# A change to a kernel

A Trainium2 kernel in raw Bass. Each change is traced through the code before it is run; then its result is given, and at the end why.

## The inputs

From the reference program:

~~~python
kernel_name = 'mk_cond_resid_d2_seqx_r4_0ec575'
~~~

The reference program's inputs, by name, type and shape:

~~~text
x: float32 [64, 64, 1024]
itok_B_8_3872: int32 [64]
itok_B_0_7: int32 [64]
L0_cond_log_dt: float32 [64]
L0_cond_C: float32 [64, 64, 2]
L0_cond_log_A_real: float32 [64, 64]
L0_cond_A_imag: float32 [64, 64]
L0_cond_D: float32 [64]
L1_cond_W: float32 [1024, 1024]
L1_cond_Wr: float32 [8, 1024]
L1_cond_A: float32 [8, 16, 1024]
L1_cond_B: float32 [8, 1024, 16]
~~~

## The kernel

This version passes the check below. Parts that the changes do not touch are left out, as marked.

~~~python
import math
from contextlib import ExitStack
from functools import partial
import concourse.bass as bass
from concourse import mybir
F32 = mybir.dt.float32
F32R = mybir.dt.float32r
I32 = mybir.dt.int32
U32 = mybir.dt.uint32
ALU = mybir.AluOpType
ACT = mybir.ActivationFunctionType
P = 128
SEQS, HEADS, LEN = 64, 64, 1024
MODES = 64
CH = LEN // P
# ... lines 16 to 26 left out
POWERS = SPAN + 1
CARRIED = CH - 1
EVENS, ODDS = slice(0, CARRIED, 2), slice(1, CARRIED - 1, 2)
KPITCH = 2 * P
DUO = 4
DUOS = HEADS // DUO
SQUARE, HALF = 32, LEN // 2
MAGIC = 1.5 * 2.0 ** 23
LN2_HI, LN2_LO = 0.693359375, -2.12194440054690583e-4
TWO_PI = 6.283185
def cond_resid_kernel(nc, x, lengths, languages, log_dt, C, log_A_real, A_imag, D, W, Wr, A, B, out):
# ... lines 38 to 40 left out
    with ExitStack() as ctx:
# ... lines 42 to 56 left out
        xt = [sb(f"xt{s}", [P, CH, P]) for s in range(2)]
        u_hi = [sb(f"u_hi{s}", [P, CH, P], F32R) for s in range(2)]
        u_lo = [sb(f"u_lo{s}", [P, CH, P], F32R) for s in range(2)]
# ... lines 60 to 65 left out
        state = sb("state", [P, 2, CARRIED, SEQS])
        swapped = sb("swapped", [P, 2, CARRIED - 1, SEQS])
        s_hi = sb("s_hi", [P, 2, CARRIED, SEQS], F32R)
        s_lo = sb("s_lo", [P, 2, CARRIED, SEQS], F32R)
# ... lines 70 to 77 left out
        warm = sb("warm", [P, 1])
        ratio = sb("ratio", [P, 1])
        half_sum = sb("half_sum", [P, 1])
        weight = sb("weight", [P, 2])
# ... lines 82 to 87 left out
        turn = sb("turn", [P, DUO, POWERS])
        angle = sb("angle", [P, DUO, POWERS])
# ... lines 90 to 100 left out
        toe_rows_back = [bass.AP(t[:, :, :].tensor, P - 1, [[2 * P, P], [P, 2], [-1, P]]) for t in toe]
        pick = sb("pick", [P, 2, 2])
        DT_RE, TURNS, CC_RE, CC_IM, A_RE, AA_RE, A_IM, AA_IM = range(8)
        tab = sb("tab", [P, 8, HEADS])
        gen_tab = sb("gen_tab", [P, 4, DUO])
        second_tab = sb("second_tab", [P, 2])
        scan_tab = sb("scan_tab", [P, 4, DUO])
        pos = sb("pos", [P, POWERS])
        phase = sb("phase", [P, 4])
# ... lines 110 to 124 left out
        dt_re, turns = par[:, 0, 0:MODES], par[:, 1, 0:MODES]
# ... lines 126 to 143 left out
        px = pb("px", [P, CH, P])
        pc = pb("pc", [P, 2, CH, SEQS])
        pmg = pb("pmg", [P, 4, 512])
        pm = pmg[:, 0:3, :]
# ... lines 148 to 158 left out
        W_, A_, WR_, B_ = range(4)
# ... lines 160 to 173 left out
        rows_in = [sem(f"rows_in{s}") for s in range(2)]
        toe_in = [sem(f"toe_in{s}") for s in range(2)]
        result_dma = [sem(f"result_dma{s}") for s in range(2)]
        px_full = sem("px_full")
        xt_ready, uhi_ready, ulo_ready = sem("xt_ready"), sem("uhi_ready"), sem("ulo_ready")
# ... lines 179 to 182 left out
        shi_ready, slo_ready = sem("shi_ready"), sem("slo_ready")
# ... lines 184 to 188 left out
        wt_full, whi_ready, wlo_ready = sem("wt_full"), sem("whi_ready"), sem("wlo_ready")
# ... lines 190 to 193 left out
        par_act, par_dve = sem("par_act"), sem("par_dve")
        prm_full, prm_ready = sem("prm_full"), sem("prm_ready")
        far_step, far_waved, far_magged, chunk_ready = sem("far_step"), sem("far_waved"), sem("far_magged"), sem("chunk_ready")
        gen_staged, scan_staged = sem("gen_staged"), sem("scan_staged")
        turn_ready, mag_ready = sem("turn_ready"), sem("mag_ready")
        angle_step, angle_ready = sem("angle_step"), sem("angle_ready")
        sin_ready, z_ready = sem("sin_ready"), sem("z_ready")
# ... lines 201 to 204 left out
        k_ready, k_stored = sem("k_ready"), sem("k_stored")
        pad_stored = sem("pad_stored")
# ... lines 207 to 213 stand in the diff
        SCAN = 8
        SWAPS = 3
        DT_STEPS = 16
        A_STEPS = 24
        CC_STEPS = 48
        @block.sync
        def _(sp):
# ... lines 221 to 224 left out
            def load_rows(b, m):
                i, s = 2 * b + m, m % 2
                for h in range(2):
                    sp.dma_start(rows[s][h * SEQS:(h + 1) * SEQS, :],
                                 bass.AP(x.tensor, (2 * i + h) * LEN, [[HEADS * LEN, SEQS], [1, LEN]])
                                 ).then_inc(rows_in[s], 16)
            def load_blocks(b, m):
                i, s = 2 * b + m, m % 2
                for k in range(P // SQUARE):
                    for d in range(SEQS // SQUARE):
                        sp.dma_start(
                            rows[s][k * SQUARE:(k + 1) * SQUARE, d * HALF:(d + 1) * HALF].rearrange(
                                "p (n l) -> p n l", l=SQUARE),
                            bass.AP(x.tensor, 2 * i * LEN + k * SQUARE + d * (SQUARE * HEADS * LEN),
                                    [[HEADS * LEN, SQUARE], [P, 2 * CH], [1, SQUARE]])
                        ).then_inc(rows_in[s], 16)
# ... lines 241 to 295 left out
            sp.wait_ge(px_full, 1)
# ... lines 297 to 300 left out
            load_rows(0, 1)
# ... lines 302 to 304 left out
            with nc.allow_non_contiguous_dma(reason="four samples"):
                sp.dma_start(bass.AP(kpad_rows.tensor, P, [[KPITCH, DUO], [1, 1]]), k_first[0:DUO, :]
# ... lines 307 to 314 left out
            sp.wait_ge(px_full, 2)
            load_w(5)
            sp.wait_ge(wt_full, w_tile(0) + 1)
            load_w(4)
# ... lines 319 to 325 stand in the diff
            load_blocks(0, 4)
            sp.wait_ge(pm_free, 6)
# ... lines 328 to 338 left out
            def step(b, m, rows_left=True, first=False):
                if rows_left:
                    sp.wait_ge(xt_ready, 2 * b + m + 3)
                    load_blocks(b, m + 4)
                block_powers(b, m + 3, first)
# ... lines 344 to 350 stand in the diff
                for m in range(2):
                    step(b, m)
# ... lines 353 to 360 left out
                    sp.dma_start(bass.AP(out.tensor, (HEADS - 2 + h) * LEN + c0, [[HEADS * LEN, SEQS], [1, c1 - c0]]),
                                 result[1][h * SEQS:(h + 1) * SEQS, c0:c1]).then_inc(result_dma[1], 16)
# ... lines 363 to 368 stand in the diff
            vec.memset(ident[:, :], 0.0).then_inc(consts, 1)
            pool.wait_ge(consts, 1)
            vec.affine_select(out=ident[:, :], in_=ident[:, :], compare_op=ALU.not_equal, fill=1.0,
                              base=0, pattern=[[-1, P]], channel_multiplier=1).then_inc(ident_ready, 1)
            vec.iota(pos[:, :], [[-1, POWERS]], base=SPAN, channel_multiplier=0,
                     allow_small_or_imprecise_dtypes=True).then_inc(consts, 1)
            vec.iota(sample_no[:, :], [[P, CH]], base=0, channel_multiplier=1,
# ... lines 376 to 381 stand in the diff
            vec.tensor_copy(lang_f[:, :], lang_i[:, :]).then_inc(masks, 1)
            pool.wait_ge(masks, 2)
            for c in range(CH):
                ins = vec.tensor_scalar(valid[:, c, :], len_f[:, :], sample_no[:, c:c + 1], 0.0, ALU.subtract, ALU.max)
# ... lines 386 to 408 stand in the diff
                vec.tensor_copy(gen_tab[:, :, :], tab[:, DT_RE:CC_IM + 1, bass.ds(g * DUO, DUO)]
                                ).then_inc(gen_staged, 1)
            def stage_scan(g):
                vec.tensor_copy(scan_tab[:, :, :], tab[:, A_RE:AA_IM + 1, bass.ds(g * DUO, DUO)]
                                ).then_inc(scan_staged, 1)
            def stage_second(g):
                vec.tensor_copy(second_tab[:, :], tab[:, CC_IM, bass.ds(g * DUO + 2, 2)]).then_inc(second_staged, 1)
            pool.wait_ge(scan, SCAN * 2)
            stage_scan(1)
            stage_second(2)
            with pool.Fori(1, LOOPS) as b:
                pool.wait_ge(z2_turned, 2 * b)
                stage_gen(b + 2)
                pool.wait_ge(scan, SCAN * (2 * b + 2))
                stage_scan(b + 1)
                pool.wait_ge(z2_turned, 2 * b + 1)
# ... lines 425 to 439 stand in the diff
                act.wait_ge(wt_full, k + 1)
                turned, hi = tile_views(k, w_hi, bt_hi)
                nc.scalar.activation(hi, turned, ACT.Copy).then_inc(whi_ready, 1)
            def copy_parameters(k, n):
                act.wait_ge(prm_full, n)
                nc.scalar.activation(tab[:, k:k + 2, :], par_psum(k).rearrange("p (k h) -> p k h", k=2), ACT.Copy
                                     ).then_inc(prm_ready, 1)
            def turns_of(g, staged, heads=range(DUO)):
                for h in heads:
                    ins = nc.scalar.activation(turn[:, h, :], pos[:, :], ACT.Identity, bias=phase[:, 0:1],
                                               scale=gen_scalar(TURNS, g, h, staged))
                if heads[-1] == DUO - 1:
                    ins.then_inc(turn_ready, 1)
            def magnitudes(g, staged, reused=False):
                if reused:
                    act.wait_ge(z_ready, g)
                for h in range(DUO):
                    ins = nc.scalar.activation(mag[:, h, :], pos[:, :], ACT.Exp,
                                               scale=gen_scalar(DT_RE, g, h, staged))
                ins.then_inc(mag_ready, 1)
            def waves(g):
                act.wait_ge(angle_ready, g + 1)
                nc.scalar.activation(angle[:, :, :], angle[:, :, :], ACT.Sin, scale=-TWO_PI).then_inc(sin_ready, 1)
            def swap_powers(g, heads=slice(0, DUO)):
                act.wait_ge(z_ready, g + 1)
                for out_half, in_half in (halves, halves[::-1]):
                    ins = nc.scalar.activation(z_swap[out_half, heads, :], Z[in_half, heads, 0:SPAN], ACT.Copy)
                return ins
# ... lines 468 to 479 left out
            def kernel_row(j):
                act.wait_ge(row_full, j + 1)
                nc.scalar.activation(k_row[j][:, :], row_psum[:, j, :], ACT.Copy).then_inc(k_ready, 1)
            def split_rows(b, m, first=False):
                i, s = 2 * b + m, m % 2
                act.wait_ge(px_full, i + 1)
                if not first:
                    act.wait_ge(ylo_ready, i - 1)
                nc.scalar.activation(xt[s][:, :, :], px[:, :, :], ACT.Copy).then_inc(xt_ready, 1)
                if not first:
                    act.wait_ge(conv_done, i - 1)
                nc.scalar.activation(u_hi[s][:, :, :], px[:, :, :], ACT.Copy).then_inc(uhi_ready, 1)
            def split_turned(b, m):
                i, s = 2 * b + m, m % 2
                act.wait_ge(xt_ready, i + 1)
                act.wait_ge(conv_done, i - 1)
                nc.scalar.activation(u_hi[s][:, :, :], xt[s][:, :, :], ACT.Copy).then_inc(uhi_ready, 1)
            def split_toe(b, m, back=toe_back, first=False):
                i, s = 2 * b + m, m % 2
                act.wait_ge(toe_in[s], 16 * (b + m // 2) + 16)
                if not first:
                    act.wait_ge(near_done, i)
                nc.scalar.activation(t_hi[:, :, :], back[s], ACT.Copy).then_inc(thi_ready, 1)
            def split_obs(b, m, first=False):
                i, s = 2 * b + m, m % 2
                act.wait_ge(z_ready, b + m // 2 + 1)
                if not first:
                    act.wait_ge(conv_done, i - 1)
                nc.scalar.activation(zo_hi[s][:, :, :], z_back[s], ACT.Copy, scale=sigma[:, 0:1]
                                     ).then_inc(zhi_ready, 1)
            def split_ctr(b, m):
                act.wait_ge(ct_full, 2 * b + m + 1)
                nc.scalar.activation(c_hi[:, :, :], ct_psum, ACT.Copy).then_inc(chi_ready, 1)
            def split_ct(b, m):
                act.wait_ge(ct_ready, 2 * b + (m - FIRST_BLOCKED + 1))
                nc.scalar.activation(c_hi[:, :, :], ct[:, :, :], ACT.Copy).then_inc(chi_ready, 1)
# ... lines 516 to 519 left out
            def copy_states(b, m, first=False):
                i = 2 * b + m
                act.wait_ge(v_full, i + 1)
                if not first:
                    act.wait_ge(slo_ready, i)
                nc.scalar.activation(state[:, :, EVENS, :], v_psum[:, :, EVENS, :], ACT.Copy).then_inc(evens_ready, 1)
                act.wait_ge(evens_ready, i + 1)
                swap_state(i, slice(0, CARRIED - 1, 2), state).then_inc(v_copied, 1)
            def swap_odd(b, m, n):
                i = 2 * b + m
                act.wait_ge(scan, SCAN * i + 2 * n + 2)
                swap_state(i, slice(2 * n + 1, 2 * n + 2), state).then_inc(swap_ready, 1)
            def split_states(b, m, first=False):
                i = 2 * b + m
                act.wait_ge(scan, SCAN * (i + 1))
                if not first:
                    act.wait_ge(conv_done, i)
                nc.scalar.activation(s_hi[:, :, :, :], state[:, :, :, :], ACT.Copy).then_inc(shi_ready, 1)
            def split_y(b, m):
                s = m % 2
                act.wait_ge(merged, 2 * b + m + 1)
                nc.scalar.activation(y_hi[s][:, :, :], xt[s][:, :, :], ACT.Copy).then_inc(yhi_ready, 1)
            def ratios(b, m):
                act.wait_ge(router, ROUTER * (2 * b + m) + 2)
                nc.scalar.activation(ratio[:, :], top[:, 0:1], ACT.Exp, scale=-1.0, bias=top[:, 1:2]
                                     ).then_inc(ratio_ready, 1)
            def split_gated(b, m):
                act.wait_ge(gt_full, 2 * b + m + 1)
                nc.scalar.activation(gt_hi[:, :], pg[:, 0:P], ACT.Copy).then_inc(gthi_ready, 1)
            def evacuate(b, m, j):
# ... lines 550 to 555 left out
                nc.scalar.activation(result[s][:, c0:c1], pm[:, n, 0:c1 - c0], ACT.Copy).then_inc(pm_free, 1)
# ... lines 557 to 561 left out
                                  result[s][h * SEQS:(h + 1) * SEQS, c0:c1]).then_inc(result_dma[s], 16)
            act.sem_inc(pm_free, 3)
            act.sem_inc(z2_turned, 1)
# ... lines 565 to 591 stand in the diff
            for q in range(2):
                nc.scalar.activation(far_wave[:, q, :, :], far_wave[:, q, :, :], ACT.Sin, scale=-TWO_PI,
                                     bias=phase[:, 2 + q:3 + q]).then_inc(far_waved, 1)
            copy_states(0, 0, first=True)
            weight(1)
            swap_odd(0, 0, 0)
            swap_powers(0, slice(2, 4))
            swap_odd(0, 0, 1)
# ... lines 600 to 617 stand in the diff
            weight(6)
            swap_odd(0, 1, 0)
            waves(1)
            weight(7)
            swap_odd(0, 1, 1)
            magnitudes(1, False, reused=True)
            swap_odd(0, 1, 2)
            weight(8)
            split_states(0, 1)
            weight(9)
            swap_powers(1)
            ratios(0, 0)
# ... lines 630 to 636 stand in the diff
            split_obs(0, 2)
            evacuate(0, 0, 0)
            evacuate(0, 0, 1)
            magnitudes(2, False, reused=True)
            split_obs(0, 3)
# ... lines 642 to 662 stand in the diff
                split_toe(b, m + 1)
                evacuate(b, m - 1, 2)
                if rows_left:
                    if m == 1:
                        split_obs(b, m + 2)
                    split_ct(b, m + 2)
                split_states(b, m + 1)
                if rows_left and m == 0:
                    split_obs(b, m + 2)
                if kernels and m == 1:
                    nc.scalar.activation(warm[:, :], phase[:, 0:1], ACT.Exp)
                ratios(b, m)
                if kernels and m == 0:
                    act.wait_ge(gen_staged, b)
                    turns_of(None, True)
                    magnitudes(None, True)
                if kernels and m == 1:
                    swap_powers(b + 2)
# ... lines 681 to 710 left out
        def _(dve):
            n_par = [0]
            def par_step(ins, behind=0):
                n_par[0] += 1
                ins.then_inc(par_dve, 1)
                dve.wait_ge(par_dve, n_par[0] - behind)
# ... lines 717 to 719 left out
            vec.memset(phase[0:MODES, 0:1], 0.25)
            vec.memset(phase[MODES:P, 0:1], 0.0)
            vec.memset(phase[0:MODES, 1:2], 0.0)
            vec.memset(sigma[0:MODES, :], 1.0)
            vec.memset(sigma[MODES:P, :], -1.0)
            vec.memset(phase[MODES:P, 1:2], 0.25).then_inc(tables, 1)
            dve.wait_ge(tables, 1)
            for h in range(2):
                vec.memset(pick[0:MODES, h, h:h + 1], 1.0)
            vec.tensor_scalar(phase[:, 2:4], phase[:, 0:2], TWO_PI, None, ALU.mult).then_inc(tables, 1)
            def angles(g, more=1):
                dve.wait_ge(turn_ready, g + 1)
                vec.tensor_scalar(angle[:, :, :], turn[:, :, :], MAGIC, None, ALU.add).then_inc(angle_step, 1)
                dve.wait_ge(angle_step, g + 1 + more)
                vec.scalar_tensor_tensor(out=angle[:, :, :], in0=angle[:, :, :], scalar=MAGIC, in1=turn[:, :, :],
                                         op0=ALU.subtract, op1=ALU.subtract).then_inc(angle_ready, 1)
            def powers(g, first=False):
                dve.wait_ge(sin_ready, g + 1)
                dve.wait_ge(mag_ready, g + 1)
                if not first:
                    dve.wait_ge(zlo_ready, 2 * g)
                    dve.wait_ge(z_swapped, g)
                vec.tensor_tensor(Z[:, :, :], angle[:, :, :], mag[:, :, :], ALU.mult).then_inc(z_ready, 1)
            def exact_exp(out, x, n, behind):
                k, q, two_k = ex_k[:, 0:n], ex_q[:, 0:n], ex_2k[:, 0:n]
                yield par_step(vec.tensor_scalar(k, x, 1.0 / math.log(2.0), MAGIC, ALU.mult, ALU.add), behind)
                yield par_step(vec.tensor_scalar(k, k, MAGIC, -126.0, ALU.subtract, ALU.max), behind)
                yield par_step(vec.tensor_scalar(k, k, 127.0, None, ALU.min), behind)
                yield par_step(vec.scalar_tensor_tensor(out=out, in0=k, scalar=-LN2_HI, in1=x,
                                                        op0=ALU.mult, op1=ALU.add), behind)
                yield par_step(vec.scalar_tensor_tensor(out=out, in0=k, scalar=-LN2_LO, in1=out,
                                                        op0=ALU.mult, op1=ALU.add), behind)
# ... lines 752 to 784 left out
            dve.wait_ge(prm_ready, 1)
# ... lines 786 to 789 left out
            ins.then_inc(turn_ready, 1)
            angles(0, more=0)
            dve.wait_ge(par_act, 4)
# ... lines 793 to 809 left out
            powers(0, first=True)
            def far_turns():
                for f in range(2):
                    vec.tensor_scalar(far_turn[:, f, :], tab[:, TURNS, :], float(SPAN << f), None, ALU.mult
                                      ).then_inc(far_step, 1)
            def far_phases():
                dve.wait_ge(far_step, 2)
                for q in range(2):
                    vec.tensor_scalar(far_wave[:, q, :, :], far_turn[:, :, :], phase[:, q:q + 1], MAGIC, ALU.add, ALU.add
                                      ).then_inc(far_step, 1)
                dve.wait_ge(far_step, 4)
                vec.scalar_tensor_tensor(
                    out=far_wave[:, :, :, :].rearrange("p q f h -> p q (f h)"),
                    in0=far_wave[:, :, :, :].rearrange("p q f h -> p q (f h)"), scalar=MAGIC,
                    in1=far_turn[:, :, :].rearrange("p f h -> p (f h)").unsqueeze(1).to_broadcast([P, 2, 2 * HEADS]),
                    op0=ALU.subtract, op1=ALU.subtract).then_inc(far_step, 1)
            def low_weight(k):
                dve.wait_ge(whi_ready, k + 1)
# ... lines 828 to 844 stand in the diff
                    blocks = rows[s][:, d * HALF:(d + 1) * HALF].rearrange("p (h c l) -> p h c l", h=2, l=SQUARE)
                    ins = vec.transpose(turned, blocks)
                ins.then_inc(xt_ready, 1)
            def split_toe(b, m, back=toe_back):
                dve.wait_ge(thi_ready, 2 * b + m + 1)
                vec.tensor_tensor(t_lo[:, :, :], back[m % 2], t_hi[:, :, :].bitcast(F32), ALU.subtract
                                  ).then_inc(tlo_ready, 1)
            def split_obs(b, m):
                s = m % 2
                dve.wait_ge(zhi_ready, 2 * b + m + 1)
                vec.scalar_tensor_tensor(out=zo_lo[s][:, :, :], in0=z_back[s], scalar=sigma[:, 0:1],
                                         in1=zo_hi[s][:, :, :].bitcast(F32), op0=ALU.mult, op1=ALU.subtract
                                         ).then_inc(zlo_ready, 1)
            def split_ctr(b, m, kernel=True):
                i, s = 2 * b + m, m % 2
                dve.wait_ge(chi_ready, i + 1)
                if kernel:
                    vec.reduce_sum(k_col[s][:, :], ct_psum[:, :, 0:MODES], axis=mybir.AxisListType.X).then_inc(k_ready, 1)
                vec.tensor_tensor(c_lo[:, :, :], ct_psum, c_hi[:, :, :].bitcast(F32), ALU.subtract
                                  ).then_inc(clo_ready, 1)
# ... lines 865 to 889 left out
            def turn_first_powers():
                dve.wait_ge(prm_ready, 2)
                dve.wait_ge(z_ready, 1)
# ... lines 893 to 895 left out
            def rotate_first_powers(j):
                if j:
                    dve.wait_ge(z_swapped, 1)
                else:
                    dve.wait_ge(z_half, 2)
                for h in (2 * j, 2 * j + 1):
                    ins = vec.scalar_tensor_tensor(out=Z2[:, h, :], in0=z_swap[:, h, :],
                                                   scalar=gen_scalar(CC_IM, 0, h, False), in1=Z2[:, h, :],
                                                   op0=ALU.mult, op1=ALU.add)
                ins.then_inc((z2_half, z2_ready)[j], 1)
            def scan_states(b, m, staged=True):
                i = 2 * b + m
                start = SCAN * i
                def add(chunks, source, at, name, into=None):
# ... lines 910 to 935 left out
            def split_states(b, m):
                i = 2 * b + m
                dve.wait_ge(shi_ready, i + 1)
                vec.tensor_tensor(s_lo[:, :, :, :], state[:, :, :, :], s_hi[:, :, :, :].bitcast(F32), ALU.subtract
                                  ).then_inc(slo_ready, 1)
            def hold():
                vec.tensor_copy(held[:, :], lang_f[:, :])
            def merge(b, m, behind_conv=hold):
                i, s = 2 * b + m, m % 2
                dve.wait_ge(ulo_ready, i + 1)
                dve.wait_ge(conv_done, i + 1)
                behind_conv()
                for h in range(2):
                    ins = vec.copy_predicated(xt[s][:, :, h * SEQS:(h + 1) * SEQS], valid[:, :, :], pc[:, h, :, :])
                ins.then_inc(merged, 1)
            def split_y(b, m):
                i, s = 2 * b + m, m % 2
                dve.wait_ge(yhi_ready, i + 1)
                vec.tensor_tensor(y_lo[s][:, :, :], xt[s][:, :, :], y_hi[s][:, :, :].bitcast(F32), ALU.subtract
                                  ).then_inc(ylo_ready, 1)
            def route(b, m, behind_logits=hold, behind_top=hold):
# ... lines 957 to 960 left out
                vec.tensor_tensor(logits[:, :], gate[:, L0:L0 + EXPERTS], bias[:, :], ALU.add).then_inc(router, 1)
# ... lines 962 to 973 left out
                vec.reciprocal(weight[:, 0:1], half_sum[:, :]).then_inc(router, 1)
                dve.wait_ge(router, base + 6)
                vec.tensor_tensor(weight[:, 1:2], weight[:, 0:1], ratio[:, :], ALU.mult).then_inc(router, 1)
                vec.tensor_scalar(gate1[:, :], expert_no[:, :], top_no[:, 0:1], weight[:, 0:1],
                                  ALU.is_equal, ALU.mult)
                dve.wait_ge(router, base + 7)
                vec.tensor_scalar(gate2[:, :], expert_no[:, :], top_no[:, 1:2], weight[:, 1:2],
                                  ALU.is_equal, ALU.mult).then_inc(router, 1)
                dve.wait_ge(router, base + 8)
                vec.tensor_tensor(gates[:, :], gate1[:, :], gate2[:, :], ALU.add).then_inc(router, 1)
# ... lines 984 to 987 left out
            def split_gated(b, m):
                dve.wait_ge(gthi_ready, 2 * b + m + 1)
                vec.tensor_tensor(gt_lo[:, :], pg[:, 0:P], gt_hi[:, :].bitcast(F32), ALU.subtract
                                  ).then_inc(gtlo_ready, 1)
# ... lines 992 to 998 stand in the diff
            dve.wait_ge(tables, 2)
            vec.scalar_tensor_tensor(out=k_first[:, :], in0=k_first[:, :], scalar=1.0, in1=d_col[:, :],
                                     op0=ALU.add, op1=ALU.add).then_inc(tables, 1)
# ... lines 1002 to 1004 left out
            for half, q, row in ((halves[0], 0, A_RE), (halves[1], 1, A_RE), (halves[1], 0, A_IM)):
                vec.tensor_tensor(tab[half, row:row + 2, :], far_wave[half, q, :, :], far_mag[half, :, :], ALU.mult)
            vec.scalar_tensor_tensor(out=tab[halves[0], A_IM:A_IM + 2, :], in0=far_wave[halves[0], 1, :, :], scalar=-1.0,
                                     in1=far_mag[halves[0], :, :], op0=ALU.mult, op1=ALU.mult).then_inc(chunk_ready, 1)
            dve.wait_ge(chunk_ready, 1)
            scanning = scan_states(0, 0, staged=False)
            next(scanning)
# ... lines 1012 to 1024 stand in the diff
            merge(0, 0)
            split_y(0, 0)
            low_weight(4)
            low_weight(5)
            scanning = scan_states(0, 1, staged=False)
            next(scanning)
            split_toe(0, 1, toe_rows_back)
            split_obs(0, 1)
            low_weight(6)
            next(scanning)
            low_weight(7)
            next(scanning)
            powers(1)
            next(scanning)
            low_weight(8)
            low_weight(9)
            route(0, 0)
            low_weight(10)
# ... lines 1043 to 1053 stand in the diff
            split_obs(0, 3)
            split_ctr(0, 3)
            next(scanning)
# ... lines 1057 to 1073 stand in the diff
                if rows_left:
                    obs_split = partial(split_obs, b, m + 2)
                    early, late = (obs_split, toe_split) if m else (toe_split, obs_split)
# ... lines 1077 to 1079 left out
                    if kernels and m == 1:
                        powers(b + 2)
                    route(b, m, partial(kernel_column, m + 2), late)
                    turn_rows(b, m + 2)
                else:
                    route(b, m, behind_top=toe_split)
                split_states(b, m + 1)
                if rows_left:
                    split_rows(b, m + 2)
                if kernels and m == 0:
                    angles(b + 2)
                merge(b, m + 1, partial(split_gated, b, m))
# ... lines 1092 to 1096 left out
                if rows_left:
                    dve.wait_ge(scan_staged, b + m // 2 + 1)
                    scanning = scan_states(b, m + 2)
# ... lines 1100 to 1113 left out
        def _(pe):
            pe.wait_ge(ident_ready, 1)
            def turn_weight(k):
                what, place, n = TILE[k]
                loaded, staged = {W_: (w_in[n], w_rows[n]), A_: (a_in, a_rows), WR_: (wr_in, wr_rows),
# ... lines 1119 to 1121 left out
                if before:
                    pe.wait_ge(wlo_ready, before[-1] + 1)
# ... lines 1124 to 1144 left out
            def keep_busy(place, n):
                for _ in range(n):
                    nc.tensor.transpose(place, ident[:, :], ident[:, :])
            def kernel_row(j):
                if j:
                    pe.wait_ge(k_ready, j)
                for h in range(2):
                    ins = nc.tensor.matmul(row_psum[:, j, :], pick[:, h, :], Z2[:, 2 * j + h, :], start=h == 0,
                                           stop=h == 1, skip_group_check=True)
                ins.then_inc(row_full, 1)
# ... lines 1155 to 1159 left out
            def turn_rows(b, m, first=False):
                i, s = 2 * b + m, m % 2
                pe.wait_ge(rows_in[s], 32 * (b + m // 2 + 1))
                if not first:
                    pe.wait_ge(v_copied, i)
                    pe.wait_ge(scan, SCAN * (i - 1) + 1)
                for c in range(CH):
                    ins = nc.tensor.transpose(px[:, c, :], rows[s][:, c * P:(c + 1) * P], ident[:, :])
                ins.then_inc(px_full, 1)
# ... lines 1169 to 1174 left out
            def convolve(b, m, first=False):
                i, s = 2 * b + m, m % 2
                pe.wait_ge(uhi_ready, i + 1)
                pe.wait_ge(ulo_ready, i + 1)
# ... lines 1179 to 1189 left out
                pe.wait_ge(shi_ready, i + 1)
                pe.wait_ge(slo_ready, i + 1)
# ... lines 1192 to 1195 left out
            def control(b, m, alone=False):
# ... lines 1197 to 1200 left out
                pe.wait_ge(uhi_ready, i + 1)
                pe.wait_ge(ulo_ready, i + 1)
# ... lines 1203 to 1221 left out
            def project(b, m, j, c0=0, c1=CH):
# ... lines 1223 to 1234 left out
            def turn_gates(b, m, tables_split=None):
                pe.wait_ge(gated_ready, 2 * b + m + 1)
                if tables_split is not None:
# ... lines 1238 to 1248 left out
            pe.wait_ge(par_dve, A_STEPS)
            turn_parameters(0)
            turn_rows(0, 0, first=True)
            turn_weight(0)
            turn_weight(1)
# ... lines 1254 to 1260 stand in the diff
            pe.wait_ge(tables, 2)
            kernel_row(0)
            pe.wait_ge(xt_ready, 1)
            control(0, 0)
# ... lines 1265 to 1276 stand in the diff
            control(0, 1)
            wait_y(0, 0)
            pe.wait_ge(wlo_ready, 4)
            project(0, 0, 0, 0, 3)
            turn_weight(6)
            project(0, 0, 0, 3, 6)
            turn_weight(7)
            project(0, 0, 0, 6, 8)
# ... lines 1285 to 1287 left out
            pe.wait_ge(wlo_ready, w_tile(2) + 1)
            project(0, 0, 1, 0, 4)
            turn_weight(9)
            project(0, 0, 1, 4, 8)
            turn_weight(10)
            pe.wait_ge(wlo_ready, 10)
            convolve(0, 1)
            turn_gates(0, 0, 2)
            pe.wait_ge(wlo_ready, WTILES)
            turn_rows(0, 2)
            project(0, 0, 2, 0, 4)
# ... lines 1299 to 1301 left out
            project(0, 0, 2, 4, 7)
            add_loras(0, 0)
            project(0, 0, 2, 7, 8)
            add_lora(BANK_ORDER[2])
            control(0, 2)
# ... lines 1307 to 1320 stand in the diff
                project(b, m, 0)
                project(b, m, 1)
                turn_gates(b, m)
                convolve(b, m + 1)
                if rows_left:
                    control(b, m + 2, alone=True)
                project(b, m, 2, 0, 3)
                add_loras(b, m)
                project(b, m, 2, 3, 8)
# ... lines 1330 to 1337 left out
            project(LOOPS + 1, 1, 0)
            project(LOOPS + 1, 1, 1)
# ... lines 1340 to 1346 left out
def kernel(**inputs):
# ... lines 1348 to 1361 left out
~~~

## The check

Each version is built for the chip and then run in the instruction-level simulator with its race detector on. The run must end, and the outputs must be finite and agree with the reference within bounds. A version can fail by a data race, a semaphore race, a deadlock, NaN or inf, wrong values, a read of memory that it has not written, or a refusal by the build. The simulator fills memory that was never written with NaN and refuses most reads of bytes that still belong to an earlier tile.

## Change 1, to the kernel above

~~~diff
--- before.py
+++ after.py
@@ -207,7 +207,7 @@
         block = ctx.enter_context(nc.Block())
         LOOPS = PAIRS // 2 - 2
         START = 16
-        TURNED_BY_PE = 64
+        FIRST_LOADS = (64, 32 + 16 * 8)
         BLOCK_LOADS = 16 * 8
         FIRST_BLOCKED = 4
         ROUTER = 9
@@ -319,7 +319,7 @@
             sp.wait_ge(wt_full, w_tile(1) + 1)
             load_rows(0, 2)
             sp.wait_ge(wt_full, w_tile(5) + 1)
-            load_rows(0, 3)
+            load_blocks(0, 3)
             store_kernel(0, 2)
             load_toe(0, 2)
             sp.wait_ge(px_full, 3)
@@ -344,7 +344,7 @@
                 store_result(b, m)
                 store_kernel(b, m + 3)
                 load_toe(b, m + 3)
-            sp.wait_ge(px_full, 4)
+            sp.wait_ge(xt_ready, 4)
             load_blocks(0, 5)
             step(0, 1, rows_left=False, first=True)
             with sp.Fori(1, LOOPS) as b:
@@ -363,6 +363,15 @@
             store_last(0, range(2))
             store_last(1, range(2))
             store_last(2, range(1))
+        def scan_scalar(k, j, h, staged):
+            if staged:
+                n = 2 * (j % 2) + h
+                return scan_tab[:, k - A_RE, n:n + 1]
+            return tab[:, k, 2 * j + h:2 * j + h + 1]
+        def gen_scalar(k, g, h, staged):
+            if staged:
+                return gen_tab[:, k, h:h + 1]
+            return tab[:, k, DUO * g + h:DUO * g + h + 1]
         @block.gpsimd
         def _(pool):
             vec = nc.gpsimd
@@ -376,6 +385,10 @@
                      allow_small_or_imprecise_dtypes=True).then_inc(consts, 1)
             vec.iota(expert_no[:, :], [[1, EXPERTS]], base=0, channel_multiplier=0,
                      allow_small_or_imprecise_dtypes=True).then_inc(consts, 1)
+            pool.wait_ge(uhi_ready, 1)
+            pool.wait_ge(xt_ready, 1)
+            vec.tensor_tensor(u_lo[0][:, :, :], xt[0][:, :, :], u_hi[0][:, :, :].bitcast(F32), ALU.subtract
+                              ).then_inc(ulo_ready, 1)
             pool.wait_ge(small_in, 48)
             pool.wait_ge(consts, 4)
             vec.tensor_copy(len_f[:, :], len_i[:, :]).then_inc(masks, 1)
@@ -386,23 +399,43 @@
             ins.then_inc(masks, 1)
             vec.tensor_scalar(bias[:, :], expert_no[:, :], lang_f[:, :], LANG_BIAS, ALU.is_equal, ALU.mult
                               ).then_inc(masks, 1)
+            def turns_of(g):
+                pool.wait_ge(prm_ready, 1)
+                pool.wait_ge(angle_ready, g)
+                for h in range(DUO):
+                    ins = vec.tensor_scalar(turn[:, h, :], pos[:, :], gen_scalar(TURNS, g, h, False), phase[:, 0:1],
+                                            ALU.mult, ALU.add)
+                ins.then_inc(turn_ready, 1)
+            def angles(g):
+                pool.wait_ge(turn_ready, g + 1)
+                pool.wait_ge(z_ready, g)
+                vec.tensor_scalar(angle[:, :, :], turn[:, :, :], MAGIC, None, ALU.add).then_inc(angle_step, 1)
+                pool.wait_ge(angle_step, 2 * g)
+                vec.tensor_scalar(angle[:, :, :], angle[:, :, :], MAGIC, None, ALU.subtract).then_inc(angle_step, 1)
+                pool.wait_ge(angle_step, 2 * g + 1)
+                vec.tensor_tensor(angle[:, :, :], angle[:, :, :], turn[:, :, :], ALU.subtract).then_inc(angle_ready, 1)
+            def split_rows(b, m):
+                i, s = 2 * b + m, m % 2
+                pool.wait_ge(xt_ready, i + 1)
+                pool.wait_ge(uhi_ready, i + 1)
+                pool.wait_ge(ulo_ready, i)
+                vec.tensor_tensor(u_lo[s][:, :, :], xt[s][:, :, :], u_hi[s][:, :, :].bitcast(F32), ALU.subtract
+                                  ).then_inc(ulo_ready, 1)
+            def split_states(b, m):
+                pool.wait_ge(shi_ready, 2 * b + m + 1)
+                vec.tensor_tensor(s_lo[:, :, :, :], state[:, :, :, :], s_hi[:, :, :, :].bitcast(F32), ALU.subtract
+                                  ).then_inc(slo_ready, 1)
+            turns_of(1)
             pool.wait_ge(b_in, 32)
             for o in range(8):
                 vec.tensor_copy(b_sorted[:, o, :, :], b_rows[:, :, o, :]).then_inc(b_ready, 1)
-            pool.wait_ge(xt_ready, 2)
-            pool.wait_ge(uhi_ready, 2)
-            pool.wait_ge(ulo_ready, 1)
-            vec.tensor_tensor(u_lo[1][:, :, :], xt[1][:, :, :], u_hi[1][:, :, :].bitcast(F32), ALU.subtract
-                              ).then_inc(ulo_ready, 1)
-            pool.wait_ge(turn_ready, 2)
-            vec.tensor_scalar(angle[:, :, :], turn[:, :, :], MAGIC, None, ALU.add).then_inc(angle_step, 1)
-            pool.wait_ge(angle_step, 2)
-            vec.tensor_scalar(angle[:, :, :], angle[:, :, :], MAGIC, None, ALU.subtract).then_inc(angle_step, 1)
-            pool.wait_ge(angle_step, 3)
-            vec.tensor_tensor(angle[:, :, :], angle[:, :, :], turn[:, :, :], ALU.subtract).then_inc(angle_ready, 1)
-            pool.wait_ge(shi_ready, 2)
-            vec.tensor_tensor(s_lo[:, :, :, :], state[:, :, :, :], s_hi[:, :, :, :].bitcast(F32), ALU.subtract
-                              ).then_inc(slo_ready, 1)
+            angles(1)
+            split_rows(0, 1)
+            turns_of(2)
+            split_states(0, 1)
+            angles(2)
+            split_rows(0, 2)
+            split_rows(0, 3)
             pool.wait_ge(prm_ready, 2)
             pool.wait_ge(chunk_ready, 1)
             def stage_gen(g):
@@ -425,15 +458,6 @@
                 stage_second(b + 2)
             pool.wait_ge(scan, SCAN * (2 * LOOPS + 2))
             stage_scan(LOOPS + 1)
-        def scan_scalar(k, j, h, staged):
-            if staged:
-                n = 2 * (j % 2) + h
-                return scan_tab[:, k - A_RE, n:n + 1]
-            return tab[:, k, 2 * j + h:2 * j + h + 1]
-        def gen_scalar(k, g, h, staged):
-            if staged:
-                return gen_tab[:, k, h:h + 1]
-            return tab[:, k, DUO * g + h:DUO * g + h + 1]
         @block.scalar
         def _(act):
             def weight(k):
@@ -565,27 +589,27 @@
             act.sem_inc(z_stored, START)
             for s in range(2):
                 act.sem_inc(result_dma[s], START)
-            act.wait_ge(par_dve, A_STEPS)
             act.wait_ge(tables, 2)
-            nc.scalar.activation(sin1, turns, ACT.Sin, scale=TWO_PI).then_inc(par_act, 1)
-            nc.scalar.activation(sin_half, turns, ACT.Sin, scale=TWO_PI / 2).then_inc(par_act, 1)
-            copy_parameters(0, 1)
+            act.wait_ge(par_dve, DT_STEPS)
             nc.scalar.activation(expo, dt_re, ACT.Exp).then_inc(par_act, 1)
             nc.scalar.activation(tanh_half, dt_re, ACT.Tanh, scale=0.5).then_inc(par_act, 1)
+            copy_parameters(0, 1)
             act.wait_ge(consts, 3)
             act.wait_ge(prm_ready, 1)
             magnitudes(0, False)
             for f in range(2):
                 nc.scalar.activation(far_mag[:, f, :], tab[:, DT_RE, :], ACT.Exp, scale=float(SPAN << f)
                                      ).then_inc(far_magged, 1)
+            act.wait_ge(par_dve, A_STEPS)
+            nc.scalar.activation(sin1, turns, ACT.Sin, scale=TWO_PI).then_inc(par_act, 1)
+            nc.scalar.activation(sin_half, turns, ACT.Sin, scale=TWO_PI / 2).then_inc(par_act, 1)
+            act.wait_ge(px_full, 1)
+            nc.scalar.activation(u_hi[0][:, :, :], px[:, :, :], ACT.Copy).then_inc(uhi_ready, 1)
             waves(0)
+            nc.scalar.activation(xt[0][:, :, :], px[:, :, :], ACT.Copy).then_inc(xt_ready, 1)
             copy_parameters(CC_RE, 2)
             swap_powers(0, slice(0, 2)).then_inc(z_half, 1)
-            act.wait_ge(px_full, 1)
-            nc.scalar.activation(u_hi[0][:, :, :], px[:, :, :], ACT.Copy).then_inc(uhi_ready, 1)
             split_ctr(0, 0)
-            act.wait_ge(ulo_ready, 1)
-            nc.scalar.activation(xt[0][:, :, :], px[:, :, :], ACT.Copy).then_inc(xt_ready, 1)
             kernel_row(0)
             weight(0)
             act.wait_ge(far_step, 5)
@@ -600,18 +624,16 @@
             turn_second_powers()
             swap_odd(0, 0, 2)
             split_obs(0, 0, first=True)
-            split_ctr(0, 1)
-            kernel_row(1)
             split_toe(0, 0, toe_rows_back, first=True)
             split_states(0, 0, first=True)
             weight(2)
+            split_rows(0, 1, first=True)
+            split_ctr(0, 1)
+            kernel_row(1)
             weight(3)
-            split_rows(0, 1, first=True)
-            turns_of(1, False, range(0, 2))
+            weight(4)
             split_y(0, 0)
-            weight(4)
             weight(5)
-            turns_of(1, False, range(2, 4))
             copy_states(0, 1)
             split_toe(0, 1, toe_rows_back)
             split_obs(0, 1, first=True)
@@ -630,7 +652,6 @@
             weight(10)
             turn_powers(1, False)
             split_gated(0, 0)
-            turns_of(2, False)
             split_rows(0, 2)
             split_y(0, 1)
             split_ctr(0, 2)
@@ -642,21 +663,22 @@
             evacuate(0, 0, 2)
             copy_states(0, 2)
             split_ctr(0, 3)
-            for n in range(3):
-                swap_odd(0, 2, n)
+            swap_odd(0, 2, 0)
+            waves(2)
+            swap_odd(0, 2, 1)
+            split_turned(0, 3)
+            swap_odd(0, 2, 2)
+            nc.scalar.activation(warm[:, :], phase[:, 0:1], ACT.Exp)
+            ratios(0, 1)
             split_states(0, 2)
-            ratios(0, 1)
-            waves(2)
             split_toe(0, 2)
+            swap_powers(2)
             split_gated(0, 1)
-            split_rows(0, 3)
-            swap_powers(2)
             turn_powers(2, False)
+            split_y(0, 2)
+            copy_states(0, 3)
             evacuate(0, 1, 0)
             evacuate(0, 1, 1)
-            copy_states(0, 3)
-            split_y(0, 2)
-            nc.scalar.activation(warm[:, :], phase[:, 0:1], ACT.Exp)
             for n in range(3):
                 swap_odd(0, 3, n)
             def step(b, m, rows_left=True, kernels=True):
@@ -828,17 +850,15 @@
                 turned, hi = tile_views(k, w_hi, bt_hi)
                 vec.tensor_tensor(tile_views(k, w_lo, bt_lo)[1], turned, hi.bitcast(F32), ALU.subtract
                                   ).then_inc(wlo_ready, 1)
-            def split_rows(b, m, source=None):
-                i, s = 2 * b + m, m % 2
-                if source is None:
-                    dve.wait_ge(xt_ready, i + 1)
-                    source = xt[s]
+            def split_rows(b, m):
+                i, s = 2 * b + m, m % 2
+                dve.wait_ge(xt_ready, i + 1)
                 dve.wait_ge(uhi_ready, i + 1)
-                vec.tensor_tensor(u_lo[s][:, :, :], source[:, :, :], u_hi[s][:, :, :].bitcast(F32), ALU.subtract
+                vec.tensor_tensor(u_lo[s][:, :, :], xt[s][:, :, :], u_hi[s][:, :, :].bitcast(F32), ALU.subtract
                                   ).then_inc(ulo_ready, 1)
             def turn_rows(b, m):
                 i, s = 2 * b + m, m % 2
-                dve.wait_ge(rows_in[s], TURNED_BY_PE + BLOCK_LOADS * (b + m // 2 - 1))
+                dve.wait_ge(rows_in[s], FIRST_LOADS[s] + BLOCK_LOADS * (b + m // 2 - 1))
                 dve.wait_ge(ylo_ready, i - 1)
                 for d in range(SEQS // SQUARE):
                     turned = xt[s][:, :, :].rearrange("p c (h d b) -> p h c d b", h=2, b=SQUARE)[:, :, :, d, :]
@@ -992,7 +1012,6 @@
             turn_first_powers()
             rotate_first_powers(0)
             far_turns()
-            split_rows(0, 0, source=px)
             split_ctr(0, 0, kernel=False)
             far_phases()
             dve.wait_ge(d_in, 16)
@@ -1012,13 +1031,13 @@
             low_weight(1)
             next(scanning)
             next(scanning)
-            rotate_first_powers(1)
+            split_obs(0, 0)
             next(scanning)
-            split_obs(0, 0)
-            split_ctr(0, 1, kernel=False)
             split_toe(0, 0, toe_rows_back)
             split_states(0, 0)
+            rotate_first_powers(1)
             low_weight(2)
+            split_ctr(0, 1, kernel=False)
             low_weight(3)
             dve.wait_ge(masks, 4)
             dve.wait_ge(xt_ready, 1)
@@ -1043,11 +1062,10 @@
             rotate_powers(1, False)
             split_gated(0, 0)
             merge(0, 1)
-            angles(2)
-            split_rows(0, 2)
             split_y(0, 1)
             split_ctr(0, 2)
             split_obs(0, 2)
+            turn_rows(0, 3)
             dve.wait_ge(scan_staged, 1)
             scanning = scan_states(0, 2)
             next(scanning)
@@ -1057,17 +1075,13 @@
             next(scanning)
             next(scanning)
             route(0, 1)
+            powers(2)
+            split_toe(0, 2)
             split_states(0, 2)
-            split_toe(0, 2)
-            powers(2)
-            split_gated(0, 1)
-            split_rows(0, 3)
-            merge(0, 2)
             rotate_pair(2, 0, [gen_scalar(CC_IM, 2, h, False) for h in range(2)])
-            scanning = scan_states(0, 3)
-            next(scanning)
+            merge(0, 2, partial(split_gated, 0, 1))
             split_y(0, 2)
-            for _ in scanning:
+            for _ in scan_states(0, 3):
                 pass
             def step(b, m, rows_left=True, kernels=True, ahead=True):
                 toe_split = partial(split_toe, b, m + 1)
@@ -1254,7 +1268,7 @@
             pe.wait_ge(par_dve, CC_STEPS)
             pe.wait_ge(prm_ready, 1)
             turn_parameters(CC_RE)
-            keep_busy(pm[:, 2, 0:P], 10)
+            keep_busy(pm[:, 2, 0:P], 14)
             pe.wait_ge(z2_half, 1)
             pe.wait_ge(prm_ready, 2)
             turn_powers(0, 0, first=True)
@@ -1265,12 +1279,12 @@
             turn_weight(2)
             turn_rows(0, 1)
             keep_busy(pg[:, 0:P], 24)
+            pe.wait_ge(wlo_ready, 2)
+            convolve(0, 0, first=True)
             turn_powers(0, 1)
             kernel_row(1)
             pe.wait_ge(k_ready, 2)
             turn_weight(3)
-            pe.wait_ge(wlo_ready, 2)
-            convolve(0, 0, first=True)
             turn_weight(4)
             pe.wait_ge(merged, 1)
             turn_weight(5)
@@ -1307,14 +1321,14 @@
             turn_powers(0, 3)
             wait_y(0, 1)
             project(0, 1, 0)
-            turn_rows(0, 3)
             project(0, 1, 1)
             project(0, 1, 2, 0, 4)
             turn_gates(0, 1, 4)
             convolve(0, 2)
+            control(0, 3, alone=True)
+            project(0, 1, 2, 4, 6)
             add_loras(0, 1)
-            control(0, 3)
-            project(0, 1, 2, 4, 8)
+            project(0, 1, 2, 6, 8)
             add_lora(BANK_ORDER[2])
             def step(b, m, rows_left=True):
                 wait_y(b, m)
~~~

### Trace

1. The hunks, in the diff's order.
 - Constants: `TURNED_BY_PE` becomes `FIRST_LOADS = (64, 160)`.
 - Sync: tile 3 arrives by `load_blocks`; tile 5's load waits on `xt_ready` 4 in place of `px_full` 4.
 - Helpers `scan_scalar` and `gen_scalar` move above the Pool block.
 - Pool: gains u_lo of tiles 0, 2 and 3, turns of groups 1 and 2, and angles of group 2; it keeps u_lo of tile 1, angles 1 and s_lo of tile 1. Semaphores: `ulo_ready`, `turn_ready`, `angle_step`, `angle_ready`, `slo_ready`.
 - ACT: Exp and Tanh before Sin; xt[0] no longer waits on `ulo_ready`; its turns of groups 1 and 2 are gone; tile 3 uses `split_turned`; the order is shuffled.
 - DVE: loses `split_rows` for tiles 0, 2 and 3 and `angles(2)`; gains `turn_rows(0, 3)`.
 - PE: convolve(0,0) earlier, `turn_rows(0, 3)` gone, `control(0, 3, alone=True)`, more keep_busy.

2. rows_in counts. Slot 1 gets 2 DMAs for tile 1 (32), then 8 for tile 3 (128), which is 160. `turn_rows(0,3)` waits 160 + 128*(0+1-1) = 160. Tile 5 waits 288 = 160 + 128. Slot 0 gets 32 + 32 = 64, and tile 4 waits 64 + 128 = 192. All full counts. Rows[1] is overwritten for tile 3 after `px_full` 2, and for tile 5 after `xt_ready` 4, whose increment follows the DVE transposes of rows[1].

3. xt_ready has two writers: ACT gives 1, 2, 3 and DVE gives 4. Can DVE's come before ACT's third? DVE runs `split_y(0,1)` first, which waits `yhi_ready` 2; ACT issues that after `split_rows(0, 2)`, and ACT is strict FIFO. It also waits `ylo_ready` 2, so xt[1] is free. Ordered.

4. u_lo[0]. Pool waits `uhi_ready` 1 and `xt_ready` 1 before reading xt[0] and u_hi[0]. No PSUM operand is on Pool, since xt replaces px. `merge(0,0)` rewrites xt[0] only after `ulo_ready` 1. ACT's path to these copies waits on tables, par_dve, prm_full, `consts` 3, px_full and angle_ready; Pool's third consts increment is issued before the new waits, so there is no cycle.

5. par_act order. Exp and Tanh now give 1 and 2, the Sins 3 and 4. The printed DVE wait is `par_act, 4`, covering all four. DVE reached A_STEPS earlier without any par_act, because ACT used to wait for A_STEPS first; PE's turn_parameters(0) needs that same count. Whether dt_re is final at step 16 lies in omitted lines.

6. ulo_ready: Pool gives 1 to 4, DVE gives 5. Could tile 4's increment meet the wait of tile 3? DVE reaches it only after finishing `scan_states(0, 3)`, fed by v_full 4 from `control(0,3)`, and control waits `ulo_ready` i+1 = 4. That chain orders it.

7. PE and ACT order around convolve(0,0). It needs shi and slo 1, toe and obs; ACT and DVE both produce these before their `split_ctr(0,1)`, and turn_powers(0,1) comes after the convolve. No circle. `split_y(0,2)` before `evacuate(0,1,0)` needs conv_done 3; PE's projections of tile 1 use the banks freed by `evacuate(0,0,*)`, so they go ahead. The extra waits chosen by `alone=True` are in omitted lines; the steady loop calls control that way.

8. turn_ready and turn. DVE gives 1, Pool's `turns_of(1)` waits `angle_ready` 1 and gives 2, `turns_of(2)` waits `angle_ready` 2 and gives 3. ACT's first loop `turns_of(None, True)` rewrites turn after `waves(2)` waited `angle_ready` 3 on the same queue. The buffer is safe.

9. angle_step counts. `angles(0, more=0)` on DVE makes 1. Pool `angles(1)`: first increment makes 2, it waits 2*1 = 2; the second makes 3, it waits 3. Pool `angles(2)`: makes 4, waits 4; makes 5, waits 5. Pool is consistent with itself.

10. What does DVE's helper expect next? It has `dve.wait_ge(angle_step, g + 1 + more)` with `more=1`. Before the change group 2 was on DVE: from 3 to 4, wait 2+1+1 = 4; group 3 went to 5, wait 5. Now Pool's group 2 adds two increments, so the count entering group 3 is already 5. The loop still calls `angles(b + 2)`, untouched. At b = 1, m = 0, g = 3: the wait is for 5, which holds before the first `tensor_scalar` (the increment to 6) has completed.

11. Does another line order the pair? The `tensor_scalar` writes all of angle, and the next DVE instruction, `scalar_tensor_tensor`, reads angle as in0 and writes it. Only the angle_step wait stands between them. `dve.wait_ge(turn_ready, g + 1)` comes before both. The Trainium skill's Vector engine page states that the DRAIN does not make a same-engine read after write safe, and that the tail of the writer's output can be read stale. The read and rewrite are therefore unordered against the first write.

12. Middle and last trips. Group g enters with g+2 and waits g+2: at g = 8 the count is 10 and the wait is for 10. The lag is never repaired, so each trip with kernels has the race. The wait is over-satisfied, so it cannot hang, and angle_step increments stay ordered among themselves through angle_ready and turn_ready, so this is not two increments competing for one wait.

13. slo_ready. Pool's tile 1 follows DVE's tile 0, and `copy_states(0,2)` waits `slo_ready` 2 before tile 2's states exist. Sound.

14. Weighing. The prologue traces clean on the printed lines. The certain fault is the missing unit in DVE's angle_step wait from group 3 on, met on every schedule in the first loop trip. The forecast is a data race on `angle` between two consecutive Vector instructions.

Verdict before the run: it fails with a data race (chance of passing: 4 in 100).

### Result

The version deadlocked.

~~~text
DeadlockException: Deadlock detected!
simulate(): machine quiescent with 11 timeline(s) still parked — deadlock:
  Core 0: DVE waits for PL, PL waits for ACT, ACT waits for DVE.
  The program has branches, so an instruction said to be still to come may never run.
  Core 0: DVE is stuck at I-1361 (EventSemaphore, just before kernel.py:931): scan_staged (Sem169) is 0 and must be >= 1. PL I-469 (TensorCopy, kernel.py:445) would add 1, but comes 3 instructions after I-464, where PL is stuck; 2 more instructions would add to it.
  Core 0: PL is stuck at I-464 (EventSemaphore, just before kernel.py:422): uhi_ready (Sem108) is 3 and must be >= 4. ACT I-702 (Activation, kernel.py:520) would add 1, but comes 7 instructions after I-693, where ACT is stuck; 4 more instructions would add to it.
  Core 0: ACT is stuck at I-693 (Activation, kernel.py:542): scan (Sem119) is 16 and must be >= 18. DVE I-1363 (TensorScalarPtr, kernel.py:931) would add 1, but comes 2 instructions after I-1361, where DVE is stuck; 47 more i
~~~

## Trying a fix

The message, cut at its end, shows a circle. DVE waits for `scan_staged` 1 before `scan_states(0, 2)`. Pool must give it in `stage_scan(1)`, but stands earlier, in the added `split_rows(0, 3)`, at `uhi_ready` 3 of 4. ACT gives the fourth in `split_turned(0, 3)`, but stands in `swap_odd(0, 2, 0)`: `SCAN * 2 + 2` is 18, `scan` is 16, and the rest comes from DVE's blocked scan. Pool must stage group 1 before tile 3's subtraction. Moving that call behind `stage_second(2)` supplies this and keeps ACT's new order. Separately, trace steps 10 to 12 hold: Pool's `angles(2)` adds two to `angle_step`, so DVE's group g enters with g + 2 and must wait for g + 3; the default `more` must be 2.

~~~diff
--- before.py
+++ after.py
@@ -436,5 +436,4 @@
             angles(2)
             split_rows(0, 2)
-            split_rows(0, 3)
             pool.wait_ge(prm_ready, 2)
             pool.wait_ge(chunk_ready, 1)
@@ -450,4 +449,5 @@
             stage_scan(1)
             stage_second(2)
+            split_rows(0, 3)
             with pool.Fori(1, LOOPS) as b:
                 pool.wait_ge(z2_turned, 2 * b)
@@ -750,5 +750,5 @@
                 vec.memset(pick[0:MODES, h, h:h + 1], 1.0)
             vec.tensor_scalar(phase[:, 2:4], phase[:, 0:2], TWO_PI, None, ALU.mult).then_inc(tables, 1)
-            def angles(g, more=1):
+            def angles(g, more=2):
                 dve.wait_ge(turn_ready, g + 1)
                 vec.tensor_scalar(angle[:, :, :], turn[:, :, :], MAGIC, None, ALU.add).then_inc(angle_step, 1)
~~~

`stage_scan(1)` needs only `scan` 16, already reached, so DVE's scan, ACT's swaps and `split_turned(0, 3)` can advance before Pool's subtraction. `control(0, 3, alone=True)` still waits for `ulo_ready` 4. For group 3, `angle_step` enters at 5, becomes 6, and the wait is now 6; later groups keep pace. The remaining risk is another circle or race further on, especially in left-out waits around tile 3 and the first loop trip. Chance of passing: 77 in 100.

The patched version passed the check.

The run confirms that the three hunks together pass; no hunk was tested alone, and the patched version was not run on a chip. The patch cures both faults. It gives up Pool's early subtraction for tile 3, which now also stands behind `stage_scan(1)` and its `scan` wait. Besides `scan` 16, Pool also waits for `prm_ready` 2 and `chunk_ready` 1 before `stage_scan(1)`; DVE had passed waits for both before it stopped, so they do not hold Pool. From the printed lines, issuing ACT's `split_turned(0, 3)` before `swap_odd(0, 2, 0)` would also break the circle, untested.

## Why change 1 failed

The deciding rule is in the code: each engine issues its waits in program order, and the message and the printed lines show no increment of the three semaphores from outside the cycle. Before the change, Pool ran no tile 3 split, and nothing ahead of `stage_scan(1)` needed tile 2's scan. A chip would hang as well (not run).

For `angle`, a wait on the first instruction's own increment protects the pair only when its count cannot be met without that increment. `more=1` did that while Pool added two increments for group 1 alone.

The trace in hindsight. Step 14's "The prologue traces clean" does not hold. Step 6's ordering claim holds, but it took `v_full` 4, `control(0,3)` and `ulo_ready` 4 as events that happen, and never asked what stands ahead of Pool's `split_rows(0, 3)` or behind it. Step 4 tested for a cycle only at u_lo[0]. Listing what follows on Pool and what precedes `split_turned(0, 3)` on ACT would have exposed the circle.

The arithmetic of steps 9 to 11 holds. The failing program stopped before the loop, so this race was not run. Step 14 says that the race is met on every schedule in the first loop trip; the deadlock keeps this version from reaching that trip. The patched version does not have it: with `more=2`, group 3 waits for 6, which only its own first increment supplies.

To carry over. When work with a new wait is inserted into an engine's in-order queue, list the increments that now stand behind it and follow the new wait through the other engines' queues, to see whether its producer depends on one of them.
